# Attention output turn: transposes spread over schedule ticks, and the second layer's softmax normalisation moved from the Vector engine to Scalar and GpSimd

A Trainium2 kernel in raw Bass, reviewed for correctness before it was run.

## The reference

~~~python
import numpy as np
import jax
import jax.numpy as jnp
def _softmax(x, axis=-1):
    return jax.nn.softmax(x, axis=axis)
def _gelu(x):
    return jax.nn.gelu(x, approximate=True)
def _silu(x):
    return jax.nn.silu(x)
def _sigmoid(x):
    return jax.nn.sigmoid(x)
def _layernorm(x, axis=-1, eps=1e-05):
    m = jnp.mean(x, axis=axis, keepdims=True)
    v = jnp.var(x, axis=axis, keepdims=True)
    return (x - m) / jnp.sqrt(v + eps)
def _scatter_add(tgt, idx, src, axis=0):
    return tgt.at[idx].add(src)
def _segment_sum(src, seg, n):
    return jax.ops.segment_sum(src, seg, n)
kernel_name = 'mk_seq_postln_d2_jaxref_r8_32e182'
def setup_inputs(seed: int=0):
    np.random.seed(seed)
    _w = jnp.asarray
    def _L0_attn_setup():
        import jax, jax.numpy as jnp
        import numpy as np
        B, S, D, H = (2, 256, 128, 16)
        HD = D // H
        FF = 512
        NUM_ITERS = 8
        DT = 0.1
        LN_EPS = 1e-05
        def _ln(x, g, b):
            m = jnp.mean(x, axis=-1, keepdims=True)
            v = jnp.var(x, axis=-1, keepdims=True)
            return (x - m) * jax.lax.rsqrt(v + LN_EPS) * g + b
        def _forward(x, qkv_w, qkv_b, out_w, out_b, g_attn, b_attn, g1, b1, g2, b2, w_ctx, w_x, b_inl, ff_w1, ff_b1, ff_w2, ff_b2):
            b, s, d = x.shape
            xn = _ln(x, g_attn, b_attn)
            qkv = (xn @ qkv_w + qkv_b).reshape(b, s, 3, H, HD)
            qkv = jnp.transpose(qkv, (2, 0, 3, 1, 4))
            q, k, v = (qkv[0], qkv[1], qkv[2])
            scores = jnp.einsum('bhqd,bhkd->bhqk', q, k) / np.sqrt(HD).astype(np.float32)
            causal = jnp.triu(jnp.ones((s, s), dtype=bool), 1)
            scores = jnp.where(causal[None, None], -jnp.inf, scores)
            attn_w = jax.nn.softmax(scores, axis=-1)
            attn = jnp.einsum('bhqk,bhkd->bhqd', attn_w, v)
            attn = jnp.transpose(attn, (0, 2, 1, 3)).reshape(b, s, d)
            attn = attn @ out_w + out_b
            x = x + attn
            ctx = attn.reshape(b * s, d)
            xs = _ln(x, g1, b1).reshape(b * s, d)
            vs = jnp.zeros_like(xs)
            def step(carry, _):
                xs, vs = carry
                u = jnp.tanh(ctx @ w_ctx + xs @ w_x + b_inl)
                vn = vs + DT * (u - xs - vs)
                xn_ = xs + DT * vn
                return ((xn_, vn), None)
            (xs, vs), _ = jax.lax.scan(step, (xs, vs), None, length=NUM_ITERS)
            x = x + xs.reshape(b, s, d)
            h = _ln(x, g2, b2)
            h = jax.nn.gelu(h @ ff_w1 + ff_b1, approximate=False)
            x = x + (h @ ff_w2 + ff_b2)
            return x
        key = jax.random.key(seed)
        ks = jax.random.split(key, 16)
        def xav(k, shape):
            lim = np.sqrt(6.0 / (shape[0] + shape[1]))
            return jax.random.uniform(k, shape, minval=-lim, maxval=lim, dtype=jnp.float32)
        return {'x': jax.random.normal(ks[0], (B, S, D), dtype=jnp.float32), 'qkv_w': xav(ks[1], (D, 3 * D)), 'qkv_b': jnp.zeros((3 * D,), jnp.float32), 'out_w': xav(ks[2], (D, D)), 'out_b': jnp.zeros((D,), jnp.float32), 'g_attn': jnp.ones((D,), jnp.float32), 'b_attn': jnp.zeros((D,), jnp.float32), 'g1': jnp.ones((D,), jnp.float32), 'b1': jnp.zeros((D,), jnp.float32), 'g2': jnp.ones((D,), jnp.float32), 'b2': jnp.zeros((D,), jnp.float32), 'w_ctx': xav(ks[3], (D, D)), 'w_x': xav(ks[4], (D, D)), 'b_inl': jnp.zeros((D,), jnp.float32), 'ff_w1': xav(ks[5], (D, FF)), 'ff_b1': jnp.zeros((FF,), jnp.float32), 'ff_w2': xav(ks[6], (FF, D)), 'ff_b2': jnp.zeros((D,), jnp.float32)}
    _L0_attn_in = _L0_attn_setup()
    def _L0_ffn_setup():
        import jax, jax.numpy as jnp
        import numpy as np
        R = 64
        key = jax.random.key(seed)
        k1, k2, k3 = jax.random.split(key, 3)
        B, S, D_IN, D_OUT = (8, 512, 128, 128)
        x = jax.random.normal(k1, (B, S, D_IN), dtype=jnp.float32)
        weight = jax.random.normal(k2, (D_OUT, D_IN), dtype=jnp.float32) * (1.0 / np.sqrt(D_IN))
        disha = jax.random.normal(k3, (R, D_OUT), dtype=jnp.float32) * 0.01
        return {'x': x, 'weight': weight, 'disha': disha}
    _L0_ffn_in = _L0_ffn_setup()
    def _L1_attn_setup():
        import jax, jax.numpy as jnp
        import numpy as np
        B, S, E, H = (4, 256, 128, 16)
        HD = E // H
        key = jax.random.key(seed)
        ks = jax.random.split(key, 5)
        scale = 1.0 / np.sqrt(E)
        x = jax.random.normal(ks[0], (B, S, E), dtype=jnp.float32)
        Wqkv = jax.random.uniform(ks[1], (E, 3 * E), dtype=jnp.float32, minval=-scale, maxval=scale)
        bqkv = jax.random.uniform(ks[2], (3 * E,), dtype=jnp.float32, minval=-scale, maxval=scale)
        Wout = jax.random.uniform(ks[3], (E, E), dtype=jnp.float32, minval=-scale, maxval=scale)
        bout = jax.random.uniform(ks[4], (E,), dtype=jnp.float32, minval=-scale, maxval=scale)
        return {'x': x, 'Wqkv': Wqkv, 'bqkv': bqkv, 'Wout': Wout, 'bout': bout}
    _L1_attn_in = _L1_attn_setup()
    def _L1_ffn_setup():
        import jax, jax.numpy as jnp
        import numpy as np
        HIDDEN = 128
        INTER = 512
        key = jax.random.key(seed)
        k1, k2, k3, k4, k5 = jax.random.split(key, 5)
        hidden_states = jax.random.normal(k1, (4, 256, HIDDEN), dtype=jnp.float32)
        W1 = jax.random.normal(k2, (HIDDEN, INTER), dtype=jnp.float32) * (1.0 / np.sqrt(HIDDEN))
        b1 = jax.random.normal(k3, (INTER,), dtype=jnp.float32) * 0.02
        W2 = jax.random.normal(k4, (INTER, HIDDEN), dtype=jnp.float32) * (1.0 / np.sqrt(INTER))
        b2 = jax.random.normal(k5, (HIDDEN,), dtype=jnp.float32) * 0.02
        return {'hidden_states': hidden_states, 'W1': W1, 'b1': b1, 'W2': W2, 'b2': b2}
    _L1_ffn_in = _L1_ffn_setup()
    _d = {'L0_attn_x': _L0_attn_in['x'], 'L0_attn_qkv_w': _L0_attn_in['qkv_w'], 'L0_attn_qkv_b': _L0_attn_in['qkv_b'], 'L0_attn_out_w': _L0_attn_in['out_w'], 'L0_attn_out_b': _L0_attn_in['out_b'], 'L0_attn_g_attn': _L0_attn_in['g_attn'], 'L0_attn_b_attn': _L0_attn_in['b_attn'], 'L0_attn_g1': _L0_attn_in['g1'], 'L0_attn_b1': _L0_attn_in['b1'], 'L0_attn_g2': _L0_attn_in['g2'], 'L0_attn_b2': _L0_attn_in['b2'], 'L0_attn_w_ctx': _L0_attn_in['w_ctx'], 'L0_attn_w_x': _L0_attn_in['w_x'], 'L0_attn_b_inl': _L0_attn_in['b_inl'], 'L0_attn_ff_w1': _L0_attn_in['ff_w1'], 'L0_attn_ff_b1': _L0_attn_in['ff_b1'], 'L0_attn_ff_w2': _L0_attn_in['ff_w2'], 'L0_attn_ff_b2': _L0_attn_in['ff_b2'], 'L0_ffn_weight': _L0_ffn_in['weight'], 'L0_ffn_disha': _L0_ffn_in['disha'], 'L1_attn_Wqkv': _L1_attn_in['Wqkv'], 'L1_attn_bqkv': _L1_attn_in['bqkv'], 'L1_attn_Wout': _L1_attn_in['Wout'], 'L1_attn_bout': _L1_attn_in['bout'], 'L1_ffn_W1': _L1_ffn_in['W1'], 'L1_ffn_b1': _L1_ffn_in['b1'], 'L1_ffn_W2': _L1_ffn_in['W2'], 'L1_ffn_b2': _L1_ffn_in['b2']}
    _x0 = _d['L0_attn_x']
    _d['L0_attn_x'] = jax.random.normal(jax.random.fold_in(jax.random.key(seed), 1), (4, 1024, 128), dtype=_x0.dtype)
    del _x0
    return _d
def reference(L0_attn_x, L0_attn_qkv_w, L0_attn_qkv_b, L0_attn_out_w, L0_attn_out_b, L0_attn_g_attn, L0_attn_b_attn, L0_attn_g1, L0_attn_b1, L0_attn_g2, L0_attn_b2, L0_attn_w_ctx, L0_attn_w_x, L0_attn_b_inl, L0_attn_ff_w1, L0_attn_ff_b1, L0_attn_ff_w2, L0_attn_ff_b2, L0_ffn_weight, L0_ffn_disha, L1_attn_Wqkv, L1_attn_bqkv, L1_attn_Wout, L1_attn_bout, L1_ffn_W1, L1_ffn_b1, L1_ffn_W2, L1_ffn_b2):
    def _L0_attn_ref(x, qkv_w, qkv_b, out_w, out_b, g_attn, b_attn, g1, b1, g2, b2, w_ctx, w_x, b_inl, ff_w1, ff_b1, ff_w2, ff_b2):
        import jax, jax.numpy as jnp
        import numpy as np
        B, S, D, H = (2, 256, 128, 16)
        HD = D // H
        FF = 512
        NUM_ITERS = 8
        DT = 0.1
        LN_EPS = 1e-05
        def _ln(x, g, b):
            m = jnp.mean(x, axis=-1, keepdims=True)
            v = jnp.var(x, axis=-1, keepdims=True)
            return (x - m) * jax.lax.rsqrt(v + LN_EPS) * g + b
        def _forward(x, qkv_w, qkv_b, out_w, out_b, g_attn, b_attn, g1, b1, g2, b2, w_ctx, w_x, b_inl, ff_w1, ff_b1, ff_w2, ff_b2):
            b, s, d = x.shape
            xn = _ln(x, g_attn, b_attn)
            qkv = (xn @ qkv_w + qkv_b).reshape(b, s, 3, H, HD)
            qkv = jnp.transpose(qkv, (2, 0, 3, 1, 4))
            q, k, v = (qkv[0], qkv[1], qkv[2])
            scores = jnp.einsum('bhqd,bhkd->bhqk', q, k) / np.sqrt(HD).astype(np.float32)
            causal = jnp.triu(jnp.ones((s, s), dtype=bool), 1)
            scores = jnp.where(causal[None, None], -jnp.inf, scores)
            attn_w = jax.nn.softmax(scores, axis=-1)
            attn = jnp.einsum('bhqk,bhkd->bhqd', attn_w, v)
            attn = jnp.transpose(attn, (0, 2, 1, 3)).reshape(b, s, d)
            attn = attn @ out_w + out_b
            x = x + attn
            ctx = attn.reshape(b * s, d)
            xs = _ln(x, g1, b1).reshape(b * s, d)
            vs = jnp.zeros_like(xs)
            def step(carry, _):
                xs, vs = carry
                u = jnp.tanh(ctx @ w_ctx + xs @ w_x + b_inl)
                vn = vs + DT * (u - xs - vs)
                xn_ = xs + DT * vn
                return ((xn_, vn), None)
            (xs, vs), _ = jax.lax.scan(step, (xs, vs), None, length=NUM_ITERS)
            x = x + xs.reshape(b, s, d)
            h = _ln(x, g2, b2)
            h = jax.nn.gelu(h @ ff_w1 + ff_b1, approximate=False)
            x = x + (h @ ff_w2 + ff_b2)
            return x
        return _forward(x, qkv_w, qkv_b, out_w, out_b, g_attn, b_attn, g1, b1, g2, b2, w_ctx, w_x, b_inl, ff_w1, ff_b1, ff_w2, ff_b2)
    def _L0_ffn_ref(x, weight, disha):
        import jax, jax.numpy as jnp
        import numpy as np
        R = 64
        result = jnp.einsum('bsd,od->bso', x, weight)
        r = disha.shape[0]
        pooled = x.reshape(*x.shape[:-1], x.shape[-1] // r, r).sum(axis=-2)
        return result + pooled @ disha
    def _L1_attn_ref(x, Wqkv, bqkv, Wout, bout):
        import jax, jax.numpy as jnp
        import numpy as np
        B, S, E, H = (4, 256, 128, 16)
        HD = E // H
        b, s, e = x.shape
        qkv = x @ Wqkv + bqkv
        qkv = qkv.reshape(b, s, H, 3 * HD)
        q, k, v = (qkv[..., :HD], qkv[..., HD:2 * HD], qkv[..., 2 * HD:])
        scores = jnp.einsum('bqhd,bkhd->bhqk', q, k) / jnp.sqrt(jnp.float32(HD))
        attn = jax.nn.softmax(scores, axis=-1)
        out = jnp.einsum('bhqk,bkhd->bqhd', attn, v).reshape(b, s, e)
        return out @ Wout + bout
    def _L1_ffn_ref(hidden_states, W1, b1, W2, b2):
        import jax, jax.numpy as jnp
        import numpy as np
        HIDDEN = 128
        INTER = 512
        h = jax.nn.relu(jnp.einsum('bsh,hi->bsi', hidden_states, W1) + b1)
        return jnp.einsum('bsi,ih->bsh', h, W2) + b2
    x = L0_attn_x
    x = _layernorm(x + _L0_attn_ref(x, L0_attn_qkv_w, L0_attn_qkv_b, L0_attn_out_w, L0_attn_out_b, L0_attn_g_attn, L0_attn_b_attn, L0_attn_g1, L0_attn_b1, L0_attn_g2, L0_attn_b2, L0_attn_w_ctx, L0_attn_w_x, L0_attn_b_inl, L0_attn_ff_w1, L0_attn_ff_b1, L0_attn_ff_w2, L0_attn_ff_b2), axis=-1)
    x = _layernorm(x + _L0_ffn_ref(x, L0_ffn_weight, L0_ffn_disha), axis=-1)
    x = _layernorm(x + _L1_attn_ref(x, L1_attn_Wqkv, L1_attn_bqkv, L1_attn_Wout, L1_attn_bout), axis=-1)
    x = _layernorm(x + _L1_ffn_ref(x, L1_ffn_W1, L1_ffn_b1, L1_ffn_W2, L1_ffn_b2), axis=-1)
    return x
_drawn_inputs = setup_inputs
def setup_inputs(seed=0):
    import zlib
    import numpy as np
    out = dict(_drawn_inputs(seed))
    spreads = {'L0_attn_qkv_b': (0.0, 0.1),
     'L0_attn_out_b': (0.0, 0.1),
     'L0_attn_g_attn': (1.0, 0.6),
     'L0_attn_b_attn': (0.0, 0.1),
     'L0_attn_g1': (1.0, 0.2),
     'L0_attn_b1': (0.0, 0.271),
     'L0_attn_g2': (1.0, 0.2),
     'L0_attn_b2': (0.0, 0.416),
     'L0_attn_b_inl': (0.0, 0.8),
     'L0_attn_ff_b1': (0.0, 0.296),
     'L0_attn_ff_b2': (0.0, 0.268)}
    factors = {'L0_attn_w_ctx': 4.26, 'L1_ffn_b1': 4.999, 'L1_ffn_b2': 3.447}
    for name, (base, spread) in spreads.items():
        noise = np.random.default_rng([zlib.crc32(name.encode()), seed]).standard_normal(out[name].shape)
        drawn = base * np.exp(spread * noise) if base else spread * noise
        out[name] = jnp.asarray(drawn.astype(out[name].dtype))
    for name, factor in factors.items():
        out[name] = (out[name] * factor).astype(out[name].dtype)
    return out
~~~

## The kernel before

This version passed the check below.

Parts that the change does not touch are left out, as marked.

~~~python
import concourse.bass as bass
from concourse import mybir
from collections import namedtuple
from contextlib import ExitStack
F32 = mybir.dt.float32
BF16 = mybir.dt.bfloat16
ALU = mybir.AluOpType
ACT = mybir.ActivationFunctionType
AX_X = mybir.AxisListType.X
P = 128
B, SEQ, D = 4, 1024, 128
H, HD = 16, 8
FF = 512
ITERS = 8
DT = 0.1
EPS = 1e-5
TOK = B * SEQ
TILES = TOK // P
BANK = 512
CH = 512
CT = CH // P
QPART = (0, 0, 0, 1, 1, 2)
KPART = (0, 1, 2, 0, 1, 0)
NPROD = len(QPART)
PARTS = 3
MROW = NPROD * HD
ROWS = 64
GH = 4
PAIRS = GH // 2
NG = H // GH
QT = SEQ // P
QH = SEQ // CH
NGRP = B * NG
NPER = NGRP * QH
SCALE = 1.0 / float(HD) ** 0.5
BF16_ONES = 1.0 + 0x3F80 / 2 ** 23
def part_runs(order):
    out = []
    for j, part in enumerate(order):
        if out and part == order[j - 1] + 1:
            out[-1][2] += 1
        else:
            out.append([j, part, 1])
    return out
LOADS = 2 * 16 * (len(part_runs(QPART)) + len(part_runs(KPART)))
W_AT = {}
_at = 0
for _n, _w in (("q0", D), ("k0", D), ("v0", D), ("o0", D), ("ctx", D), ("x", D), ("f1", FF), ("f2", FF),
               ("lin", D), ("dis", D), ("q1", D), ("k1", D), ("v1", D), ("o1", D), ("g1", FF), ("g2", FF)):
    W_AT[_n] = (_at, _w)
    _at += _w
W_COLS = _at
C_AT = {n: i for i, n in enumerate(
    ("bq0", "bk0", "bo0", "g_attn", "b_attn", "g1", "b1", "g2", "b2", "b_inl", "f0", "f1", "f2", "f3",
     "bq1", "bk1", "h0", "h1", "h2", "h3"))}
R_AT = {n: i for i, n in enumerate(("bv0", "fb2", "bv1", "bo1", "hb2"))}
def pairs_by_width(w):
    return [tuple(range(PAIRS))] if w * PAIRS <= BANK else [(h2,) for h2 in range(PAIRS)]
def max_units(causal):
    out = []
    for qt in range(QT):
        keys = (qt + 1) * P if causal else SEQ
        for n, at in enumerate(range(0, keys, BANK)):
            w = min(BANK, keys - at)
            out += [(qt // CT, pairs, qt, n, at, w) for pairs in pairs_by_width(w)]
    return out
def key_steps(causal):
    return [(qh, kt, max(0, kt * P - qh * CH) if causal else 0) for qh in range(QH) for kt in range(QT)
            if not causal or kt * P < (qh + 1) * CH]
def key_units(steps):
    return [(n, pairs) for n, (_, _, lo) in enumerate(steps) for pairs in pairs_by_width(CH - lo)]
Stage = namedtuple("Stage", "sync gpsimd scalar vector tensor")
def stage_semaphores(nc, ctx, prefix):
    return lambda n: ctx.enter_context(nc.semaphore(f"{prefix}_{n}"))
def load_group(sp, scr, slots, loaded, g):
    b, u = divmod(g, NG)
    for side, order in enumerate((QPART, KPART)):
        for j, part, n in part_runs(order):
            heads = scr[side][part * HD:(part + n) * HD, u * GH:(u + 1) * GH, b * SEQ:(b + 1) * SEQ]\
                .rearrange("d (h two) t -> two d h t", two=2)
            for par in range(2):
                sp.dma_start(slots[side][u][ROWS * par + j * HD:ROWS * par + (j + n) * HD, :, :], heads[par])\
                    .then_inc(loaded[u], 16)
class Units:
    def __init__(self):
        self.max_unit, self.key_unit, self.step, self.step_last = [], [], [], []
        self.m_ends, self.k_ends, self.first_step, self.last_step = [], [], [], []
        self.first_unit, self.masks = [], [0]
        for layer in range(2):
# ... lines 90 to 111 left out
    def order(self, layer):
        start = self.end[0] if layer else 0
        qs = range(layer * NPER, (layer + 1) * NPER)
        ks = [start] + [self.k_ends[q] for q in qs]
        longest = max(e - s for s, e in zip(ks, ks[1:QH + 1]))
        ahead = longest + 10
        out = []
        for i in range(start, self.end[layer]):
            out += [(i, ("key", i)), (i - ahead, ("max", i))]
        for m in range(self.first_step[qs[0]], self.steps_end[layer]):
            last = self.step_last[m]
            if m == 0 or self.step_last[m - 1] == last - 1:
                out.append((last + 2, ("weigh", m, 0, 1)))
            else:
                out += [(last + 2, ("weigh", m, 0, 2)), (last + 3, ("weigh", m, 1, 2))]
        for q in qs:
            out += [(self.m_ends[q] - ahead, ("split", q)), (self.m_ends[q] - 1 - ahead + 4, ("turn_max", q)),
                    (self.k_ends[q] + 2, ("evacuate", q)), (self.k_ends[q] + 4, ("turn_out", q))]
        kinds = ("split", "key", "max", "weigh", "evacuate", "turn_max", "turn_out")
        return [(t - start, e) for t, e in sorted(out, key=lambda x: (x[0], kinds.index(x[1][0]), x[1][1:]))]
def attention(nc, ctx, all_units, place, scr, scr_m, slots, loaded, handed, v_tm, attn_tm, ident, mask2, id2, ident_bf,
              halved, pT, ps):
    PRING, MCOLS = 4, GH * CT
    u = all_units
    def sb(n, shape, dt):
        return ctx.enter_context(nc.sbuf_tensor(f"l_{n}", shape, dt))
    sem = stage_semaphores(nc, ctx, "l")
    Qs, Ks = slots
    vs = [sb(f"vs{i}", [P, QT, GH, 32], F32) for i in range(2)]
    negp = [sb(f"negp{i}", [P, GH, CT, 2], F32) for i in range(2)]
    negm = [sb(f"negm{i}", [P, GH, CT], F32) for i in range(2)]
    rest = sb("rest", [P, MCOLS], F32)
    parts = [sb(f"parts{i}", [P, 3, MCOLS], BF16) for i in range(2)]
    msp = [sb(f"msp{i}", [3 * MCOLS, P], BF16) for i in range(2)]
    outT = sb("outT", [P, CH], F32)
    rc = sb("rc", [P, CT, GH], F32)
    pv_ps = ps[:, 6 * BANK:7 * BANK]
    def slot(entry):
        n = place.slot[entry]
        if n == RING:
            return ps[:, 7 * BANK:8 * BANK].unsqueeze(1)
        return ps[:, 2 * n * BANK:(2 * n + 2) * BANK].rearrange("p (two c) -> p two c", two=2)
    max_rows = [sem(f"max_rows{i}") for i in range(4)]
    (scored, reduced, masked, evacuated, out_turned, recips, max_split, split_part,
     max_turned, max_copied, max_stored, v_clear, v_ready, cleared, joined) = (sem(n) for n in (
         "scored reduced masked evacuated out_turned recips max_split split_part "
         "max_turned max_copied max_stored v_clear v_ready cleared joined").split())
    keyed, exped, weighed, normed = handed.keyed, handed.exped, handed.weighed, handed.normed
    def load(sp, g):
        layer, at = divmod(g, NGRP)
        if at % NG == 0:
            sp.wait_ge(handed.written[layer][at // NG], 32)
        load_group(sp, scr[layer], slots, loaded[layer], at)
    def sync(sp, entry):
        if entry[0] == "load":
            if entry[1] == 0:
                sp.wait_ge(handed.ones_set, NG)
            elif entry[1] == NGRP:
                sp.wait_ge(keyed, u.end[0])
            load(sp, entry[1])
        elif entry[0] == "key":
            g = u.key_unit[entry[1]][0]
            if entry[1] == u.first_unit[g] and g % NGRP + 3 < NGRP:
                if g % NGRP:
                    sp.wait_ge(keyed, u.first_unit[g] + 1)
# ... lines 177 to 179 left out
        elif entry[0] == "turn_max":
            q = entry[1]
            g, qh = divmod(q, QH)
            layer, at = divmod(q, NPER)
            sp.wait_ge(max_copied, q + 1)
            sp.dma_start(scr_m[layer][at, :, :], msp[q % 2][:, :]).then_inc(max_stored, 16)
            sp.wait_ge(max_stored, 16 * (q + 1))
            mine = scr_m[layer][at, :, :].rearrange("(s h two t) c -> two s h t c", s=3, two=2, t=CT)
            for par in range(2):
                dst = Qs[g % NG][ROWS * par + MROW:ROWS * par + MROW + 3, :, qh * CH:(qh + 1) * CH]
                sp.dma_start(dst.rearrange("p h (t c) -> p h t c", c=P), mine[par]).then_inc(max_rows[q % 4], 16)
    def clear_values(pool):
        for i in range(2):
            pool.memset(vs[i][:, :, :, :], 0.0).then_inc(v_clear, 1)
        pool.wait_ge(v_clear, 2)
        for i in range(2):
            pool.memset(vs[i][:, :, :, HD:HD + 1], 1.0).then_inc(v_clear, 1)
        pool.wait_ge(v_clear, 4)
    def values(pool, g):
        layer, at = divmod(g, NGRP)
        b, n = divmod(at, NG)
        pool.wait_ge(handed.v_made[layer], b + 1)
        if g >= 2:
            pool.wait_ge(weighed, u.last_step[QH * (g - 2) + QH - 1] + 1)
        pool.tensor_copy(vs[g % 2][:, :, :, 0:HD],
                         v_tm[:, b * QT:(b + 1) * QT, n * GH * HD:(n + 1) * GH * HD]
                         .rearrange("p t (h d) -> p t h d", d=HD)).then_inc(v_ready, 1)
    def gpsimd(pool, entry):
        if entry[0] == "load":
            if entry[1] % NGRP == 0:
                values(pool, entry[1])
        elif entry[0] == "split":
            q = entry[1]
            flat, to = negm[q % 2].rearrange("p h t -> p (h t)"), parts[q % 2]
            pool.wait_ge(joined, q + 1)
            if q >= 2:
                pool.wait_ge(max_turned, q - 1)
            pool.tensor_copy(to[:, 0, :], flat).then_inc(split_part, 1)
            pool.wait_ge(split_part, 3 * q + 1)
            pool.tensor_tensor(rest[:, :], flat, to[:, 0, :], ALU.subtract).then_inc(split_part, 1)
            pool.wait_ge(split_part, 3 * q + 2)
            pool.tensor_copy(to[:, 1, :], rest[:, :]).then_inc(split_part, 1)
            pool.wait_ge(split_part, 3 * q + 3)
            pool.tensor_tensor(to[:, 2, :], rest[:, :], to[:, 1, :], ALU.subtract).then_inc(max_split, 1)
        elif entry[0] == "key":
            g, m, _ = u.key_unit[entry[1]]
            _, _, _, lo, cut = u.step[m]
            if entry[1] == u.first_unit[g] + 4 and (g + 1) % NGRP:
                values(pool, g + 1)
            if cut and u.step_last[m] == entry[1]:
                pool.wait_ge(exped, u.step_last[m] + 1)
                blk = pT[m % PRING][:, :, lo:lo + P]
                pool.affine_select(out=blk, in_=blk, compare_op=ALU.is_ge, fill=0.0, base=0,
                                   pattern=[[0, GH], [1, P]], channel_multiplier=-1).then_inc(masked, 1)
    def scalar(act, entry):
        if entry[0] == "key":
            g, m, pairs = u.key_unit[entry[1]]
            lo, layer = u.step[m][3], g // NGRP
# ... lines 238 to 242 left out
            if m >= PRING:
                act.wait_ge(weighed, m - PRING + 1)
            src = slot(entry)[:, :, 0:len(pairs) * (CH - lo)].rearrange("p two (h c) -> p two h c", h=len(pairs))
            dst = pT[m % PRING].rearrange("p (h two) c -> p two h c", two=2)[:, :, pairs[0]:pairs[-1] + 1, lo:CH]
            act.activation(dst, src, ACT.Exp, scale=SCALE).then_inc(exped, 1)
        elif entry[0] == "evacuate":
            q = entry[1]
            act.wait_ge(weighed, u.last_step[q] + 1)
            if q:
                act.wait_ge(out_turned, q)
            act.activation(outT[:, :], pv_ps, ACT.Copy).then_inc(evacuated, 1)
        elif entry[0] == "turn_max":
            q = entry[1]
            act.wait_ge(max_turned, q + 1)
            if q >= 2:
                act.wait_ge(max_stored, 16 * (q - 1))
            src = slot(entry)[0:3 * MCOLS, 0, 0:P // 2].bitcast(BF16)
            act.activation(msp[q % 2][:, :], src, ACT.Copy).then_inc(max_copied, 1)
    def clear_maxima(dve):
        dve.memset(negp[0][:, :, :, 1], 3.0e38).then_inc(cleared, 1)
        dve.memset(negp[1][:, :, :, 1], 3.0e38).then_inc(cleared, 1)
        dve.wait_ge(cleared, 2)
    def vector(dve, entry):
        if entry[0] == "max":
            g, qh, pairs, qt, part, at, w, _ = u.max_unit[entry[1]]
            q = g * QH + qh
            dve.wait_ge(scored, entry[1] + 1)
            src = slot(entry)[:, :, 0:len(pairs) * w].rearrange("p two (h k) -> p two h k", h=len(pairs))
            dst = negp[q % 2].rearrange("p (h two) t n -> p two h t n", two=2)[
                :, :, pairs[0]:pairs[-1] + 1, qt - qh * CT, part]
            dve.tensor_reduce(dst, src, AX_X, ALU.max, negate=True).then_inc(reduced, 1)
            if entry[1] + 1 == u.m_ends[q]:
                dve.wait_ge(reduced, u.m_ends[q])
                if q >= 2:
                    dve.wait_ge(max_split, q - 1)
                dve.tensor_tensor(negm[q % 2][:, :, :], negp[q % 2][:, :, :, 0], negp[q % 2][:, :, :, 1], ALU.min)\
                    .then_inc(joined, 1)
        elif entry[0] == "turn_out":
            q = entry[1]
            layer, at = divmod(q // QH, NGRP)
            qh = q % QH
            b, n = divmod(at, NG)
            if n == 0 and qh == 0:
                dve.wait_ge(handed.parted[layer][0], b + 1)
            src = slot(entry)[:, 0, :].rearrange("p (t h c) -> p t h c", t=CT, h=GH)
            dve.wait_ge(out_turned, q + 1)
            if q:
                dve.wait_ge(normed, q)
            dve.reciprocal(rc[:, :, :], src[:, :, :, HD]).then_inc(recips, 1)
            dve.wait_ge(recips, q + 1)
            dst = attn_tm[:, b * QT + qh * CT:b * QT + (qh + 1) * CT, n * GH * HD:(n + 1) * GH * HD]
            dve.tensor_tensor(dst.rearrange("p t (h d) -> p t h d", d=HD), src[:, :, :, 0:HD],
                              rc[:, :, :].unsqueeze(3).to_broadcast([P, CT, GH, HD]), ALU.mult)\
                .then_inc(normed, 1)
    def slot_free(pe, entry):
        if place.before[entry] is None:
            return
        kind, i = place.before[entry]
        if kind == "max":
            pe.wait_ge(reduced, i + 1)
        elif kind == "key":
            pe.wait_ge(exped, i + 1)
        elif kind == "turn_max":
            pe.wait_ge(max_copied, i + 1)
        elif kind == "turn_out":
            pe.wait_ge(normed, i + 1)
        elif kind == "first":
            pe.wait_ge(handed.v_made[0], i + 1)
        elif kind == "mid":
            pe.wait_ge(handed.v_made[1], i + 1)
        else:
            pe.wait_ge(handed.out_made, i + 1)
    def tensor(pe, entry):
        if entry[0] == "max":
            g, qh, pairs, qt, part, at, w, causal = u.max_unit[entry[1]]
            s = g % NG
            if entry[1] == u.first_unit[g]:
                pe.wait_ge(loaded[g // NGRP][s], LOADS * (g % NGRP // NG + 1))
            if entry[1] == 0:
                pe.wait_ge(halved, 8 * 16)
            slot_free(pe, entry)
            to = slot(entry)
            for i, h2 in enumerate(pairs):
                outs = [to[:, par, i * w:(i + 1) * w] for par in range(2)]
# ... lines 327 to 330 left out
                if causal and at + w == (qt + 1) * P:
                    for j in range(2):
                        for par in range(2):
                            r = ROWS * par
                            last = pe.matmul(outs[par][:, w - P:w], id2[r:r + ROWS, j, :], mask2[r:r + ROWS, j, :],
                                             start=False, stop=True, skip_group_check=True)
            last.then_inc(scored, 1)
        elif entry[0] == "key":
            g, m, pairs = u.key_unit[entry[1]]
# ... lines 340 to 352 left out
        elif entry[0] == "weigh":
# ... lines 354 to 356 left out
            if piece == 0:
                if cut:
                    pe.wait_ge(masked, u.masks[m + 1])
                else:
                    pe.wait_ge(exped, u.step_last[m] + 1)
                if m == u.first_step[g * QH]:
                    pe.wait_ge(v_ready, g + 1)
                if m == u.first_step[q]:
                    if q % NPER == 0:
                        pe.wait_ge(handed.v_made[g // NGRP], B)
                    if q:
                        pe.wait_ge(evacuated, q)
            wide = (CH - lo) // of
            a = lo + piece * wide
            for h in range(GH):
                last = pe.matmul(pv_ps[32 * h:32 * h + 32, a:a + wide], vs[g % 2][:, kt, h, :],
                                 pT[m % PRING][:, h, a:a + wide], start=m == u.first_step[q] and piece == 0,
                                 stop=True, skip_group_check=True)
            if piece == of - 1:
                last.then_inc(weighed, 1)
        elif entry[0] == "turn_max":
            q = entry[1]
            slot_free(pe, entry)
            pe.wait_ge(max_split, q + 1)
            to = slot(entry)[0:3 * MCOLS, 0, 0:P // 2].bitcast(BF16)
            pe.transpose(to, parts[q % 2].rearrange("p s c -> p (s c)"), ident_bf).then_inc(max_turned, 1)
        elif entry[0] == "turn_out":
            q = entry[1]
            slot_free(pe, entry)
            pe.wait_ge(evacuated, q + 1)
            to = slot(entry)[:, 0, :]
            for t in range(CT):
                last = pe.transpose(to[:, t * P:(t + 1) * P], outT[:, t * P:(t + 1) * P], ident)
            last.then_inc(out_turned, 1)
    def bank_free(pe, what):
        slot_free(pe, what)
    return Stage(sync, gpsimd, scalar, vector, tensor), clear_values, clear_maxima, bank_free, evacuated, v_ready
class Norms:
    STATS = {("first", "norm"): 0, ("mid", "turn_out"): 1, ("mid", "turn_xs"): 2, ("mid", ("down", 3)): 3,
             ("mid", "lin"): 4, ("last", "norm5"): 5, ("last", "norm6"): 6}
    SCALES = {("first", "scale"): 0, ("mid", "scale1"): 1, ("mid", "scale2"): 2, ("mid", "scale3"): 3,
              ("mid", "scale4"): 4, ("last", "scale5"): 5, ("last", "scale6"): 6}
    def __init__(self, ctx, nc, consts, order):
        sem = stage_semaphores(nc, ctx, "n")
        self.eps, self.neg_half, self.zero = consts
        self.stats_in, self.mean_var, self.eps_added, self.rooted, self.shifted, self.scaled, self.scaled_too = (
            sem(n) for n in ("stats_in", "mean_var", "eps_added", "rooted", "shifted", "scaled", "scaled_too"))
        def count(table):
            mine = [(table[e[0], e[1]], e[2]) for e in order if len(e) == 3 and (e[0], e[1]) in table]
            return {x: n + 1 for n, x in enumerate(mine)}
        self.stats_no, self.scale_no = count(self.STATS), count(self.SCALES)
        self.root_no = self.scale_no
class RowNorm:
    def __init__(self, ctx, nc, norms, which):
        def sb(n, shape):
            return ctx.enter_context(nc.sbuf_tensor(f"n{which}_{n}", shape, F32))
# ... lines 413 to 416 left out
    def halves(self):
        return [(half, range(half * QT // 2, (half + 1) * QT // 2)) for half in range(2)]
    def stats(self, dve, b, src):
        at = 2 * self.norms.stats_no[self.which, b] - 1
        for half, tiles in self.halves():
# ... lines 422 to 428 left out
    def root(self, pool, b):
        at = 2 * self.norms.root_no[self.which, b] - 1
        made = 2 * self.norms.stats_no[self.which, b] - 1
        for half, tiles in self.halves():
# ... lines 433 to 445 left out
            pool.tensor_tensor(self.shift[:, b, of], self.minus[:, b, of], self.rs[:, b, of], ALU.mult)\
                .then_inc(self.norms.shifted, 1)
    def scale(self, act, b, src, dst):
        at = 2 * self.norms.root_no[self.which, b] - 1
        act.wait_ge(self.norms.shifted, (at + 1) // 2)
# ... lines 451 to 453 left out
        last.then_inc(self.norms.scaled, 1)
    def scale_rest(self, dve, b, src, dst):
        dve.wait_ge(self.norms.rooted, 2 * self.norms.root_no[self.which, b])
        for t in self.halves()[1][1]:
# ... lines 458 to 460 left out
    def wait_scaled(self, eng, b):
        eng.wait_ge(self.norms.scaled, self.norms.scale_no[self.which, b])
        eng.wait_ge(self.norms.scaled_too, self.norms.scale_no[self.which, b])
def turn_batch(pe, bank, src, ident):
    for t in range(QT):
        last = pe.transpose(bank[:, t * P:(t + 1) * P], src[:, t * P:(t + 1) * P], ident)
    return last
def batch_mm(pe, bank, weight, src, start=True):
    for i in range(QH):
        last = pe.matmul(bank[:, i * CH:(i + 1) * CH], weight, src[:, i * CH:(i + 1) * CH], start=start, stop=True,
                         skip_group_check=not start)
    return last
def batch_tokens_out(pe, bank, src, weight):
    for t in range(QT):
        last = pe.matmul(bank[:, t * P:(t + 1) * P], src[:, t * P:(t + 1) * P], weight, start=True, stop=True)
    return last
BETA = (1.0 - DT) ** 0.5
# ... lines 478 to 483 left out
FIRST_STEPS = ["norm", "scale", "turn", "q", "k", "v"]
def first_stage(nc, ctx, W, C, R, scr, work, bank, handed, x_in, x_tm, v_tm, attn_tm, ident, norms, small_in, w_first_in):
    sem = stage_semaphores(nc, ctx, "a")
    xT = [work[b][:, 3, :] for b in range(B)]
# ... lines 488 to 496 left out
    def sync(sp, name, b):
        if name in ("k", "v"):
            s = "kv".index(name)
            sp.wait_ge(s_parted[s], b + 1)
            dst = scr[s][:, :, b * SEQ:(b + 1) * SEQ]
            sp.dma_start(dst.rearrange("(j d) h t -> (d h) j t", d=HD), parts[b][:, s, :, :]).then_inc(written[b], 16)
    def gpsimd(pool, name, b):
        if name == "scale":
            ln.root(pool, b)
    def scalar(act, name, b):
# ... lines 507 to 516 left out
        elif name == "k":
            act.wait_ge(s_rest[0], b + 1)
            act.activation(parts[b][:, 0, 1, :], r1q[b], ACT.Copy).then_inc(s_second[0], 1)
            act.wait_ge(s_mm[1], b + 1)
            act.activation(parts[b][:, 1, 0, :], bank[b], ACT.Identity, bias=C("bk0")).then_inc(s_first[1], 1)
        elif name == "v":
            act.wait_ge(s_rest[1], b + 1)
            act.activation(parts[b][:, 1, 1, :], r1k[b], ACT.Copy).then_inc(s_second[1], 1)
    def vector(dve, name, b):
        def left(s):
# ... lines 527 to 551 left out
    def tensor(pe, name, b):
        if name == "turn":
            ln.wait_scaled(pe, b)
            turn_batch(pe, bank[b], n_tm[b], ident).then_inc(n_turned, 1)
        elif name in ("q", "k"):
            s = "qk".index(name)
# ... lines 558 to 568 left out
MID_STEPS = (["turn_attn", "out", "turn_out", "scale1", "turn1", "ctx"] + [("scan", k) for k in range(ITERS)]
             + ["turn_xs", "scale2", "turn2"] + [("up", j) for j in range(4)] + [("down", i) for i in range(4)]
             + ["scale3", "turn3", "lin", "scale4", "turn4", "q", "k", "v"])
def middle_stage(nc, ctx, W, C, R, scr, work, bank, bank_free, handed, v_copied, steps_before, x_tm, v_tm, attn_tm, ident,
                 norms, wx_of, w_lin):
    up_b = 1.0 - DT * DT
# ... lines 575 to 603 left out
    def gpsimd(pool, name, b):
        if name == "turn_attn":
            pool.wait_ge(v_copied, (b + 1) * NG)
            pool.tensor_tensor(rows(xx[b]), rows(xs_tm[b]), R("fb2").unsqueeze(1).to_broadcast([P, QT, P]),
                               ALU.add).then_inc(xb_ready, 1)
# ... lines 609 to 619 left out
    def scalar(act, name, b):
        if name == "turn_attn":
# ... lines 622 to 625 left out
            act.wait_ge(at_turned, b + 1)
            act.activation(aT[b], bank[b], ACT.Copy).then_inc(aT_ready, 1)
        elif name == "out":
            act.wait_ge(c_mm, b + 1)
# ... lines 630 to 635 left out
        elif name == "ctx":
            act.wait_ge(ctx_mm, b + 1)
            act.activation(cx[b], bank[b], ACT.Copy).then_inc(cx_ready, 1)
        elif name[0] == "scan":
            k = name[1]
# ... lines 641 to 644 left out
            if k < ITERS - 1:
                act.wait_ge(tanhed[b % 2], ITERS * (b // 2) + k + 1)
                act.activation(bank[b], cx[b], ACT.Copy).then_inc(refilled[b % 2], 1)
        elif name == "scale2":
            ln2.scale(act, b, x1[b], n_tm[b])
# ... lines 650 to 660 left out
        elif name == "turn3":
            act.wait_ge(y1_turned, b + 1)
            act.activation(yT[b], bank[b], ACT.Copy).then_inc(y1T_ready, 1)
        elif name == "scale4":
            act.wait_ge(xb_ready, b + 1)
            ln4.scale(act, b, bank[b], xs_tm[b])
        elif name == "turn4":
            act.wait_ge(y2_turned, b + 1)
            act.activation(yT[b], bank[b], ACT.Copy).then_inc(y2T_ready, 1)
        elif name in ("q", "k"):
            s = "qk".index(name)
            act.wait_ge(s_mm[s], b + 1)
            act.activation(parts[b][:, s, 0, :], bank[b], ACT.Identity, bias=C(f"b{name}1")).then_inc(s_first[s], 1)
            act.wait_ge(s_rest[s], b + 1)
            act.activation(parts[b][:, s, 1, :], (r1q, r1k)[s][b], ACT.Copy).then_inc(s_second[s], 1)
    def vector(dve, name, b):
        if name == "turn_out":
# ... lines 678 to 694 left out
        elif name[0] == "scan":
# ... lines 696 to 699 left out
            dve.scalar_tensor_tensor(out=then, in0=u[b], scalar=DT * DT / BETA ** (k + 1), in1=then,
                                     op0=ALU.mult, op1=ALU.add).then_inc(moved[b % 2], 1)
            if k < ITERS - 1:
                dve.wait_ge(moved[b % 2], ITERS * (b // 2) + k + 1)
                dve.scalar_tensor_tensor(out=now, in0=then, scalar=(2.0 - DT - DT * DT) / BETA, in1=now,
                                         op0=ALU.mult, op1=ALU.subtract).then_inc(lagged[b % 2], 1)
        elif name == "turn_xs":
            dve.wait_ge(xs_turned, b + 1)
            dve.scalar_tensor_tensor(out=x1[b], in0=bank[b], scalar=BETA ** ITERS, in1=x1[b],
                                     op0=ALU.mult, op1=ALU.add).then_inc(x2_ready, 1)
            dve.wait_ge(x2_ready, b + 1)
            ln2.stats(dve, b, x1[b])
# ... lines 712 to 736 left out
    def tensor(pe, name, b):
        if name == "turn_attn":
            pe.wait_ge(handed.normed, (b + 1) * NG * QH)
            if b == 0:
                pe.wait_ge(handed.w_in, 16)
            bank_free(pe, ("mid", b))
            turn_batch(pe, bank[b], attn[b], ident).then_inc(at_turned, 1)
        elif name == "out":
            pe.wait_ge(aT_ready, b + 1)
            batch_mm(pe, bank[b], W("o0"), aT[b]).then_inc(c_mm, 1)
        elif name == "turn_out":
            pe.wait_ge(cT_ready, b + 1)
            turn_batch(pe, bank[b], cT[b], ident).then_inc(c_turned, 1)
        elif name == "turn1":
            ln1.wait_scaled(pe, b)
            turn_batch(pe, bank[b], n_tm[b], ident).then_inc(n1_turned, 1)
        elif name == "ctx":
            pe.wait_ge(xs_ready, b + 1)
# ... lines 755 to 765 left out
        elif name == "turn_xs":
            pe.wait_ge(moved[b % 2], ITERS * (b // 2 + 1))
            turn_batch(pe, bank[b], ring[b][0], ident).then_inc(xs_turned, 1)
        elif name == "turn2":
            ln2.wait_scaled(pe, b)
            turn_batch(pe, bank[b], n_tm[b], ident).then_inc(n2_turned, 1)
        elif name[0] == "up":
            j = name[1]
# ... lines 774 to 786 left out
        elif name == "turn3":
            ln3.wait_scaled(pe, b)
            turn_batch(pe, bank[b], y1[b], ident).then_inc(y1_turned, 1)
        elif name == "lin":
            if b == 0:
# ... lines 792 to 794 left out
        elif name == "turn4":
            ln4.wait_scaled(pe, b)
            turn_batch(pe, bank[b], xs_tm[b], ident).then_inc(y2_turned, 1)
        elif name in ("q", "k"):
            s = "qk".index(name)
# ... lines 800 to 808 left out
LAST_STEPS = (["turn_attn", "out", "norm5", "scale5", "turn5"] + [("up", j) for j in range(4)]
              + [("down", i) for i in range(4)] + ["norm6", "scale6"])
def last_stage(nc, ctx, W, C, R, out, work, bank, bank_free, handed, steps_before, ln4, y2_turned, x_tm, attn_tm, ident,
               norms):
    sem = stage_semaphores(nc, ctx, "e")
# ... lines 814 to 843 left out
    def scalar(act, name, b):
        if name == "turn_attn":
# ... lines 846 to 849 left out
            act.wait_ge(at_turned, b + 1)
            act.activation(aT[b], bank[b], ACT.Copy).then_inc(aT_ready, 1)
        elif name == "scale5":
            ln5.scale(act, b, x1[b], y3[b])
        elif name == "scale6":
            ln6.scale(act, b, x4[b], y4[b])
        elif name == "turn5":
            act.wait_ge(y3_turned, b + 1)
            act.activation(hT[b], bank[b], ACT.Copy).then_inc(hT_ready, 1)
        elif name[0] == "up":
            j = name[1]
# ... lines 861 to 881 left out
    def tensor(pe, name, b):
        if name == "turn_attn":
            pe.wait_ge(handed.normed, NPER + (b + 1) * NG * QH)
            bank_free(pe, ("last", b))
            turn_batch(pe, bank[b], attn[b], ident).then_inc(at_turned, 1)
        elif name == "out":
            pe.wait_ge(aT_ready, b + 1)
            batch_tokens_out(pe, bank[b], aT[b], W("o1")).then_inc(o_mm, 1)
        elif name == "turn5":
            ln5.wait_scaled(pe, b)
            turn_batch(pe, bank[b], y3[b], ident).then_inc(y3_turned, 1)
        elif name[0] == "up":
            j = name[1]
# ... lines 895 to 908 left out
SHARED = (1, 2)
RING = 3
LEAD = 24
PACE = 3
MID_AT = (0, 8, 13, 18)
LAST_AT = (0, 8, 10, 12)
class Program:
    def __init__(self, units):
# ... lines 917 to 934 left out
        first_key = done + 1.5
        out += [(first_key + (tick if tick > 0 else tick / 2), 1, n, entry) for n, (tick, entry) in enumerate(attn[1])]
        end = first_key + units.end[1] - units.end[0]
        batches("last", LAST_STEPS, LAST_AT, end)
        self.order = [x[-1] for x in sorted(out, key=lambda x: x[:3])]
        self.slot, self.before = {}, {}
        held, had, at = {}, [None] * (RING + 1), 0
        ends = {"first": FIRST_STEPS[-1], "mid": MID_STEPS[-1], "last": LAST_STEPS[-1]}
        for entry in self.order:
            if entry[0] in ends:
                stage, name, b = entry
                if b not in held:
                    held[b] = stage
                    self.before[stage, b] = had[b]
                if name == ends[stage]:
                    had[b] = (held.pop(b), b)
            elif entry[0] in ("turn_max", "turn_out") and RING not in held:
                self.slot[entry], self.before[entry] = RING, had[RING]
                had[RING] = entry
            elif entry[0] in ("key", "max", "turn_max", "turn_out"):
                at = next(s for s in ((at + n) % RING for n in range(1, RING + 1)) if s not in held)
                self.slot[entry], self.before[entry] = at, had[at]
                had[at] = entry
Handed = namedtuple("Handed", "keyed exped weighed normed out_made wx_ready lin_ready ones_set w_in written v_mm v_made parted")
def two_layer_kernel(nc, x, w_pack, c_pack, r_pack, out):
    scr = [nc.dram_tensor(f"scr_{n}", [PARTS * HD, H, TOK], BF16, kind="Internal").ap() for n in ("q0", "k0", "q1", "k1")]
    scr_m = [nc.dram_tensor(f"scr_m{i}", [NPER, 3 * GH * CT, P], BF16, kind="Internal").ap() for i in range(2)]
    with ExitStack() as ctx:
        def sb(n, shape, dt=F32):
            return ctx.enter_context(nc.sbuf_tensor(n, shape, dt))
        def sem(n):
            return ctx.enter_context(nc.semaphore(n))
        def words(t):
            return t.rearrange("p h t -> p (h t)").bitcast(F32)
        x_tm = sb("x_tm", [P, TILES, D])
        v_tm = sb("v_tm", [P, TILES, D])
        attn_tm = sb("attn_tm", [P, TILES, D])
        w_sb = sb("w_sb", [P, W_COLS])
# ... lines 973 to 994 left out
        ps = ctx.enter_context(nc.psum_tensor("ps", [P, 8 * BANK], F32))
# ... lines 996 to 1004 left out
        W_FIRST = 3 * D
# ... lines 1006 to 1014 left out
        def free_for(of):
            def free(pe, what):
                if what[1] == RING:
                    pe.wait_ge(evacuated, of * NPER)
                else:
                    bank_free(pe, what)
# ... lines 1021 to 1027 left out
        with nc.Block() as block:
# ... lines 1029 to 1058 left out
            def _(pool):
                pool.memset(ident[:, :], 0.0).then_inc(blank, 1)
                pool.memset(mask_neg[:, :], 0.0).then_inc(blank, 1)
                for t, value in zip(consts, (EPS, -0.5, 0.0)):
# ... lines 1063 to 1070 left out
                for entry in program.order:
                    if entry == ("load", 0):
# ... lines 1073 to 1077 left out
                        pool.wait_ge(lin_added, 1)
                        pool.tensor_tensor(w_lin[:, :], w_lin[:, :], ident[:, :], ALU.add).then_inc(handed.lin_ready, 1)
                    if entry[0] in stages:
                        stages[entry[0]].gpsimd(pool, *entry[1:])
# ... lines 1082 to 1084 left out
            def _(dve):
                for u in range(NG):
                    dve.memset(words(slots[1][u][:, :, :]), BF16_ONES).then_inc(handed.ones_set, 1)
                dve.wait_ge(cut_out, 1)
                dve.tensor_copy(ident_bf[:, :], ident[:, :]).then_inc(id_ready, 1)
                clear_maxima(dve)
                for entry in program.order:
# ... lines 1092 to 1104 left out
def kernel(**inputs):
# ... lines 1106 to 1135 left out
    for name, v in (("x", a["L0_attn_x"]), ("w_pack", w_pack), ("c_pack", c_pack), ("r_pack", r_pack)):
        v = np.ascontiguousarray(v)
        arrays[f"in_{name}"] = v
        args.append(nc.dram_tensor(f"in_{name}", v.shape, mb.dt.from_np(v.dtype), kind="ExternalInput").ap())
    args.append(nc.dram_tensor("out_0", (B, SEQ, D), mb.dt.float32, kind="ExternalOutput").ap())
# ... lines 1141 to 1144 left out
~~~

## The change

The change takes load off the Vector engine during the second, non-causal attention layer. For all but its last group, ScalarE copies the transposed outputs and row sums out of PSUM into a double-buffered `sums` tile. GpSimd then raises the sums to the power -1 and multiplies. The four output transposes of each half group become separate schedule entries, in the second layer (its last half apart) spread over ticks 4 to 8 after the half's last key unit, so that TensorE can interleave them with score matmuls.

~~~diff
--- before.py
+++ after.py
@@ -55,8 +55,10 @@
      "bq1", "bk1", "h0", "h1", "h2", "h3"))}
 R_AT = {n: i for i, n in enumerate(("bv0", "fb2", "bv1", "bo1", "hb2"))}
 def pairs_by_width(w):
     return [tuple(range(PAIRS))] if w * PAIRS <= BANK else [(h2,) for h2 in range(PAIRS)]
+def turn_at(q):
+    return (4, 5, 7, 8) if NPER <= q < 2 * NPER - 1 else (4, 4, 4, 4)
 def max_units(causal):
     out = []
     for qt in range(QT):
         keys = (qt + 1) * P if causal else SEQ
@@ -69,8 +71,10 @@
             if not causal or kt * P < (qh + 1) * CH]
 def key_units(steps):
     return [(n, pairs) for n, (_, _, lo) in enumerate(steps) for pairs in pairs_by_width(CH - lo)]
 Stage = namedtuple("Stage", "sync gpsimd scalar vector tensor")
+def off_vector(q):
+    return NPER <= q < 2 * NPER - QH
 def stage_semaphores(nc, ctx, prefix):
     return lambda n: ctx.enter_context(nc.semaphore(f"{prefix}_{n}"))
 def load_group(sp, scr, slots, loaded, g):
     b, u = divmod(g, NG)
@@ -125,10 +129,11 @@
             else:
                 out += [(last + 2, ("weigh", m, 0, 2)), (last + 3, ("weigh", m, 1, 2))]
         for q in qs:
             out += [(self.m_ends[q] - ahead, ("split", q)), (self.m_ends[q] - 1 - ahead + 4, ("turn_max", q)),
-                    (self.k_ends[q] + 2, ("evacuate", q)), (self.k_ends[q] + 4, ("turn_out", q))]
-        kinds = ("split", "key", "max", "weigh", "evacuate", "turn_max", "turn_out")
+                    (self.k_ends[q] + 2, ("evacuate", q)), (self.k_ends[q] + turn_at(q)[-1], ("turn_out", q))]
+            out += [(self.k_ends[q] + at, ("turn_part", q, t)) for t, at in enumerate(turn_at(q)[:-1])]
+        kinds = ("split", "key", "max", "weigh", "evacuate", "turn_max", "turn_part", "turn_out")
         return [(t - start, e) for t, e in sorted(out, key=lambda x: (x[0], kinds.index(x[1][0]), x[1][1:]))]
 def attention(nc, ctx, all_units, place, scr, scr_m, slots, loaded, handed, v_tm, attn_tm, ident, mask2, id2, ident_bf,
               halved, pT, ps):
     PRING, MCOLS = 4, GH * CT
@@ -144,18 +149,20 @@
     parts = [sb(f"parts{i}", [P, 3, MCOLS], BF16) for i in range(2)]
     msp = [sb(f"msp{i}", [3 * MCOLS, P], BF16) for i in range(2)]
     outT = sb("outT", [P, CH], F32)
     rc = sb("rc", [P, CT, GH], F32)
+    sums = [sb(f"sums{i}", [P, CT, GH, HD + 1], F32) for i in range(2)]
+    minus_one = sb("minus_one", [P, CT, GH], F32)
     pv_ps = ps[:, 6 * BANK:7 * BANK]
     def slot(entry):
         n = place.slot[entry]
         if n == RING:
             return ps[:, 7 * BANK:8 * BANK].unsqueeze(1)
         return ps[:, 2 * n * BANK:(2 * n + 2) * BANK].rearrange("p (two c) -> p two c", two=2)
     max_rows = [sem(f"max_rows{i}") for i in range(4)]
-    (scored, reduced, masked, evacuated, out_turned, recips, max_split, split_part,
+    (scored, reduced, masked, evacuated, out_turned, out_copied, recips, max_split, split_part,
      max_turned, max_copied, max_stored, v_clear, v_ready, cleared, joined) = (sem(n) for n in (
-         "scored reduced masked evacuated out_turned recips max_split split_part "
+         "scored reduced masked evacuated out_turned out_copied recips max_split split_part "
          "max_turned max_copied max_stored v_clear v_ready cleared joined").split())
     keyed, exped, weighed, normed = handed.keyed, handed.exped, handed.weighed, handed.normed
     def load(sp, g):
         layer, at = divmod(g, NGRP)
@@ -193,9 +200,10 @@
             pool.memset(vs[i][:, :, :, :], 0.0).then_inc(v_clear, 1)
         pool.wait_ge(v_clear, 2)
         for i in range(2):
             pool.memset(vs[i][:, :, :, HD:HD + 1], 1.0).then_inc(v_clear, 1)
-        pool.wait_ge(v_clear, 4)
+        pool.memset(minus_one[:, :, :], -1.0).then_inc(v_clear, 1)
+        pool.wait_ge(v_clear, 5)
     def values(pool, g):
         layer, at = divmod(g, NGRP)
         b, n = divmod(at, NG)
         pool.wait_ge(handed.v_made[layer], b + 1)
@@ -220,8 +228,21 @@
             pool.wait_ge(split_part, 3 * q + 2)
             pool.tensor_copy(to[:, 1, :], rest[:, :]).then_inc(split_part, 1)
             pool.wait_ge(split_part, 3 * q + 3)
             pool.tensor_tensor(to[:, 2, :], rest[:, :], to[:, 1, :], ALU.subtract).then_inc(max_split, 1)
+        elif entry[0] == "turn_out" and off_vector(entry[1]):
+            q = entry[1]
+            at, qh = divmod(q - NPER, QH)
+            b, n = divmod(at, NG)
+            if n == 0 and qh == 0:
+                pool.wait_ge(handed.parted[1][0], b + 1)
+            pool.wait_ge(out_copied, q - NPER + 1)
+            pool.wait_ge(normed, q)
+            pool.tensor_tensor(rc[:, :, :], sums[q % 2][:, :, :, HD], minus_one[:, :, :], ALU.pow).then_inc(recips, 1)
+            pool.wait_ge(recips, q + 1)
+            dst = attn_tm[:, b * QT + qh * CT:b * QT + (qh + 1) * CT, n * GH * HD:(n + 1) * GH * HD]
+            pool.tensor_tensor(dst.rearrange("p t (h d) -> p t h d", d=HD), sums[q % 2][:, :, :, 0:HD],
+                               rc[:, :, :].unsqueeze(3).to_broadcast([P, CT, GH, HD]), ALU.mult).then_inc(normed, 1)
         elif entry[0] == "key":
             g, m, _ = u.key_unit[entry[1]]
             _, _, _, lo, cut = u.step[m]
             if entry[1] == u.first_unit[g] + 4 and (g + 1) % NGRP:
@@ -257,8 +278,15 @@
             if q >= 2:
                 act.wait_ge(max_stored, 16 * (q - 1))
             src = slot(entry)[0:3 * MCOLS, 0, 0:P // 2].bitcast(BF16)
             act.activation(msp[q % 2][:, :], src, ACT.Copy).then_inc(max_copied, 1)
+        elif entry[0] == "turn_out" and off_vector(entry[1]):
+            q = entry[1]
+            act.wait_ge(out_turned, q + 1)
+            if q >= NPER + 2:
+                act.wait_ge(normed, q - 1)
+            src = slot(entry)[:, 0, :].rearrange("p (t h c) -> p t h c", t=CT, h=GH)
+            act.activation(sums[q % 2][:, :, :, :], src[:, :, :, 0:HD + 1], ACT.Copy).then_inc(out_copied, 1)
     def clear_maxima(dve):
         dve.memset(negp[0][:, :, :, 1], 3.0e38).then_inc(cleared, 1)
         dve.memset(negp[1][:, :, :, 1], 3.0e38).then_inc(cleared, 1)
         dve.wait_ge(cleared, 2)
@@ -276,9 +304,9 @@
                 if q >= 2:
                     dve.wait_ge(max_split, q - 1)
                 dve.tensor_tensor(negm[q % 2][:, :, :], negp[q % 2][:, :, :, 0], negp[q % 2][:, :, :, 1], ALU.min)\
                     .then_inc(joined, 1)
-        elif entry[0] == "turn_out":
+        elif entry[0] == "turn_out" and not off_vector(entry[1]):
             q = entry[1]
             layer, at = divmod(q // QH, NGRP)
             qh = q % QH
             b, n = divmod(at, NG)
@@ -303,10 +331,12 @@
         elif kind == "key":
             pe.wait_ge(exped, i + 1)
         elif kind == "turn_max":
             pe.wait_ge(max_copied, i + 1)
+        elif kind == "turn_out" and not off_vector(i):
+            pe.wait_ge(normed, i + 1)
         elif kind == "turn_out":
-            pe.wait_ge(normed, i + 1)
+            pe.wait_ge(out_copied, i - NPER + 1)
         elif kind == "first":
             pe.wait_ge(handed.v_made[0], i + 1)
         elif kind == "mid":
             pe.wait_ge(handed.v_made[1], i + 1)
@@ -379,16 +409,18 @@
             slot_free(pe, entry)
             pe.wait_ge(max_split, q + 1)
             to = slot(entry)[0:3 * MCOLS, 0, 0:P // 2].bitcast(BF16)
             pe.transpose(to, parts[q % 2].rearrange("p s c -> p (s c)"), ident_bf).then_inc(max_turned, 1)
-        elif entry[0] == "turn_out":
+        elif entry[0] in ("turn_part", "turn_out"):
             q = entry[1]
-            slot_free(pe, entry)
-            pe.wait_ge(evacuated, q + 1)
-            to = slot(entry)[:, 0, :]
-            for t in range(CT):
-                last = pe.transpose(to[:, t * P:(t + 1) * P], outT[:, t * P:(t + 1) * P], ident)
-            last.then_inc(out_turned, 1)
+            t = entry[2] if entry[0] == "turn_part" else CT - 1
+            if t == 0:
+                slot_free(pe, ("turn_out", q))
+                pe.wait_ge(evacuated, q + 1)
+            to = slot(("turn_out", q))[:, 0, :]
+            last = pe.transpose(to[:, t * P:(t + 1) * P], outT[:, t * P:(t + 1) * P], ident)
+            if t == CT - 1:
+                last.then_inc(out_turned, 1)
     def bank_free(pe, what):
         slot_free(pe, what)
     return Stage(sync, gpsimd, scalar, vector, tensor), clear_values, clear_maxima, bank_free, evacuated, v_ready
 class Norms:
@@ -947,12 +979,14 @@
                     held[b] = stage
                     self.before[stage, b] = had[b]
                 if name == ends[stage]:
                     had[b] = (held.pop(b), b)
-            elif entry[0] in ("turn_max", "turn_out") and RING not in held:
-                self.slot[entry], self.before[entry] = RING, had[RING]
-                had[RING] = entry
-            elif entry[0] in ("key", "max", "turn_max", "turn_out"):
+            elif entry[0] in ("turn_max", "turn_part") and RING not in held:
+                if entry[0] == "turn_max" or entry[2] == 0:
+                    entry = entry if entry[0] == "turn_max" else ("turn_out", entry[1])
+                    self.slot[entry], self.before[entry] = RING, had[RING]
+                    had[RING] = entry
+            elif entry[0] in ("key", "max", "turn_max"):
                 at = next(s for s in ((at + n) % RING for n in range(1, RING + 1)) if s not in held)
                 self.slot[entry], self.before[entry] = at, had[at]
                 had[at] = entry
 Handed = namedtuple("Handed", "keyed exped weighed normed out_made wx_ready lin_ready ones_set w_in written v_mm v_made parted")
~~~

## The check

The check is the build for the chip, then a run in the instruction-level simulator with its race detector on. The run must end, and the outputs must be finite and agree with the reference within bounds. The ways it can end:

A. it passes
B. a data race: two accesses to the same memory (SBUF, PSUM or DRAM) that nothing orders, a PSUM bank conflict among them
C. a semaphore race: a wait that different increments can meet, or an increment or clear that is not ordered with a wait and can change what the wait sees
D. deadlock or hang: instructions wait on each other for ever, whether the build finds the cycle, the simulator stops, or the run times out
E. NaN or inf turns up in an output or on the way
F. wrong values: finite, but they differ from the reference by more than the check allows
G. a read of memory that was never written or still holds another tile's data, or an access out of bounds
H. the build refuses the kernel: no space, an operand or instruction that the hardware rules do not allow, or a check of the builder such as low-precision accumulation
I. the chip stops the program with an error

## The review, before the run

`NPER` is 32. `off_vector` covers q = 32..61, and the spread `turn_at` covers q = 32..62.

**Ring bank 7 between transposes (most dangerous).** The bank is assigned at `turn_part` 0 and is complete only at `turn_out`. A `turn_max` placed between them would wait for `out_copied` on TensorE before the transposes that produce it, which is a deadlock.
- In layer 1 each half has 16 max units and 16 key units, so `ahead` = 16 + 10 = 26.
- `turn_max` falls at 16c - 23, which is 9 modulo 16. The parts fall at 4, 5, 7 and 8, so the last part precedes it by one tick.
- Layer 0 has halves of 6 and 14 units, and all four entries share one tick. They sort next to each other, because `turn_part` and `turn_out` are the last two kinds.
- q = 63 also keeps 4,4,4,4.

This place deserves the least trust, but it holds.

**Slot assignment.** `turn_out` has lost its fallback to slots 0 to 2, so a `turn_part` met while `RING` is held would leave no slot and give a KeyError.
- Batch 3 of first and mid must finish before the first `weigh` of its layer (`pe.wait_ge(handed.v_made[g // NGRP], B)`).
- Batch 3 of mid and last opens with `turn_attn`, which waits for `normed` 32 or 64, so it follows the last `turn_out`.
- `RING` is therefore never held at a `turn_part`.

**Bank release.** The successor of an off-vector `turn_out` waits `out_copied` >= i - 31, and ScalarE makes exactly one increment per q from 32. After q = 62 the wait returns to `normed` 63. Batch 3 of last waits for `normed` 64. No other engine is reading bank 7 when TensorE writes it.

**outT.** `evacuated` is waited at t = 0, before the first transpose. `out_turned` rises only with the fourth, and the next evacuation waits for it. Safe.

**sums.** ScalarE writes and GpSimd reads after `out_copied` >= q - 31. Rewriting for q waits `normed` >= q - 1, meaning q - 2 is finished. q = 32 and 33 are first uses of the two buffers. Safe.

**rc, recips and normed with two producers.** GpSimd waits `normed` >= q before it touches `rc` or increments `recips`. At q = 32 that orders it after VectorE's q = 31. VectorE at q = 62 waits `normed` 62. Both semaphores thus rise in one total order, and no wait can be met by the wrong increment. GpSimd also waits `recips` q + 1 between the power and the multiply.

**attn_tm.** GpSimd repeats the `parted[1][0]` wait for each batch. Its input also descends from all four `v_made[1]` increments and from the loaded q and k parts, so earlier uses of the buffer are behind it. VectorE at 62 and 63 inherits this through `normed`. Last-stage readers wait 32 + 8(b + 1).

**Engine order.** Each new wait points to the same entry on an upstream engine or to an earlier entry. GpSimd's split at tick 6 precedes its `turn_out` at 8, and TensorE's `turn_max` at 9 needs only that split and the `out_copied` of the `turn_out` at 8. No cycle.

**minus_one.** There are five `v_clear` increments against a wait for 5, and GpSimd is its only user. Written before it is read.

**Layouts.** The copy reads [4, 4, 9] of [4, 4, 32], with column 8 the row sum, and all 512 columns are transposed. The multiply has the shape VectorE used. GpSimd touches SBUF only, which the Trainium skill's PSUM page requires.

**Numerics.** Row sums are positive after the maximum is subtracted, so pow(x, -1) is finite and agrees with a reciprocal. Norm code on GpSimd already carries a -0.5 constant tile and a `rooted` count, which suggests tensor power is accepted there, although those lines are not shown.

**Space.** About 1.2 KB per partition and one semaphore are added. The full SBUF budget is not visible. This is the main remaining doubt, with the acceptance of pow.

**Dispatch.** `turn_part` matches only the tensor branch. `Norms.count` sees its length-3 tuples, but ("turn_part", q) is in neither table.

Chances: A 83%, B 4%, C 2%, D 4%, E 1%, F 2%, G 1%, H 3%, I 0%.
Forecast: A.

## The result

The version passed the check. It also gave the right result on a Trainium2 chip.

## Which parts matter

Each of these was run through the same check:

- the change without its part at lines 224 to 261 (from `elif entry[0] == "key":`) of the kernel before: deadlocked ("DeadlockException: Deadlock detected! / simulate(): machine quiescent with 18 timeline(s) still parked — deadlock: /   core 0 I-14882: parked on SemWait { wait: SyncWait { sync_type: semaphore, id: 171, ant_name: Some("l_out_copied"), wait_mode: sem_ge_imm, wait_value: Some(1), wait_reg: None }, receive_overhead_ns: 12 }")
- the change without its part at lines 383 to 954 (from `elif entry[0] == "turn_out":`) of the kernel before: passed the check

## Why

The handoff of bank 7 decides the case. `turn_out` for q = 32..61 is now read out of PSUM by ScalarE, which increments `out_copied` once per half. The bank's next user on TensorE waits in `slot_free`: `pe.wait_ge(out_copied, i - NPER + 1)`.

The run without the new GpSimd and ScalarE branches shows that this wait is live. It deadlocked on `l_out_copied` with `wait_value: Some(1)`. With the GpSimd branch gone, `slot_free` holds the only wait left on that semaphore, and value 1 means i = 32. `place.before` is filled by walking the order, so the waiter is an entry that stands after the first `turn_part` of q = 32, where the bank is assigned. The increment should have come from ScalarE at `turn_out` 32. Its increment was gone, and VectorE skips that q through `not off_vector(entry[1])`. By the tick formulas the waiter is `turn_max` for q = 34, at tick 25 against tick 24. The message does not name the entry, and the other parked timelines are not printed.

In the full version ScalarE reaches `turn_out` 32 first and increments, so the wait ends. A `turn_max` put between the parts and `turn_out` would have waited on TensorE for a copy that needs TensorE's own fourth transpose. The offsets 4, 5, 7, 8 end one tick before 9 modulo 16, where `turn_max` falls. A last offset of 9 or 10 would have met or crossed it (not run).

The second run left out the split of the transposes and the new slot rule, and it passed. The `turn_part` entries then match no branch, and all four transposes run at `turn_out`. Spreading them is therefore not needed for the right result, and the handoff to ScalarE and GpSimd is right without it.

In the full version the fallback to slots 0 to 2 is gone for `turn_out`. Had `RING` been held at `turn_part` 0, `place.before` would have had no key for `("turn_out", q)` and the build would have stopped. The pass closes that question.

`outT` is read by transposes that now lie ticks apart. Only the fourth increments `out_turned`, and the next evacuation waits `act.wait_ge(out_turned, q)`. An increment at an earlier part could have let ScalarE, which waits `act.wait_ge(out_turned, q + 1)`, copy the bank before the fourth transpose (not run).

`sums` has two buffers. ScalarE waits `act.wait_ge(normed, q - 1)` from q = 34 on. For q = 34 that is 33, so q = 32 is finished. A wait one lower would no longer cover GpSimd's multiply for q - 2, the last reader of that buffer (not run).

`rc`, `recips` and `normed` now have two producers. Both branches wait `normed` >= q before touching `rc`, so GpSimd at 32 follows VectorE at 31, and VectorE at 62 follows GpSimd at 61. With that wait, increments from the two engines come in one order.

`minus_one` adds a fifth increment to `v_clear`, and the wait became 5. Left at 4, it could have been met before every memset was done (not run).

The evidence does not show which of these waits is needed one by one; only two parts were left out. `Program`'s tick code is partly not printed, so the interleaving with the other stages rests on the pass.

## On a chip

A simulator pass alone would leave open whether GpSimd's `ALU.pow` with exponent -1 is close enough on silicon. Two engines on bank 7 at once, which the Trainium skill's PSUM page says the hardware does not arbitrate, is a conflict that the check's race detector looks for, and the pass means it reported none. The result stated above includes a right result on a Trainium2 chip, so neither showed in the result there. How far that carries to other inputs rests on nothing shown.

## The review in hindsight

The review was right, and the step that decided it was the count for bank 7: "`turn_max` falls at 16c - 23, which is 9 modulo 16. The parts fall at 4, 5, 7 and 8". With "ScalarE makes exactly one increment per q from 32" it closed the deadlock that this change most invites. The run without the ScalarE and GpSimd branches stopped on exactly that semaphore, at the value the review's formula gives for q = 32.

The review ranked the ring between transposes as the place of least trust. The second run shows that the spreading is optional for correctness; the first shows that the new ScalarE and GpSimd branches cannot be left out while the rest of the change stays. The ranking still stands as a reading of risk, because spreading is what creates the window.

Its two open doubts, SBUF space and the acceptance of `pow` on GpSimd, were stated as open because the lines that would settle them are not printed. The pass settled both. No real flaw in the steps was found.

## What to carry to other kernels

When the reader of a PSUM bank moves to another engine, make sure that the wait that frees the bank covers the new reader, and check that the increment it needs comes for every trip that wait can name; here a missing increment stopped the run at the first one. When one step is split into several schedule entries, list what can fall between them and confirm by tick numbers that no other user of the same bank does. When two engines take turns at one semaphore, look for a wait at each change of hands that puts all increments in one order.
